# A change to a kernel

A Trainium2 kernel in raw Bass. Each change is traced through the code before it is run; then its result is given, and at the end why.

## The inputs

From the reference program:

~~~python
kernel_name = 'mk_gnn_ffn_d2_gnn_r32_d09f75'
~~~

The reference program's inputs, by name, type and shape:

~~~text
x: float32 [3125, 256]
src: int32 [50000]
dst: int32 [50000]
edge_weight: float32 [50000]
L0_gnn_W1: float32 [256, 256]
L0_gnn_W2: float32 [256, 256]
L0_ffn_gate_w: float32 [256, 8]
L0_ffn_gate_b: float32 [8]
L0_ffn_w1: float32 [8, 256, 1024]
L0_ffn_b1: float32 [8, 1024]
L0_ffn_w2: float32 [8, 1024, 256]
L0_ffn_b2: float32 [8, 256]
L1_gnn_W1: float32 [256, 256]
L1_gnn_a1_src: float32 [4, 64]
L1_gnn_a1_dst: float32 [4, 64]
L1_gnn_b1: float32 [256]
L1_gnn_ln_g: float32 [256]
L1_gnn_ln_b: float32 [256]
L1_gnn_W2: float32 [256, 256]
L1_gnn_a2_src: float32 [1, 256]
L1_gnn_a2_dst: float32 [1, 256]
L1_gnn_b2: float32 [256]
L1_ffn_W_gat: float32 [256, 16]
L1_ffn_att_src: float32 [4, 4]
L1_ffn_att_dst: float32 [4, 4]
L1_ffn_b_gat: float32 [16]
L1_ffn_ln_gamma: float32 [16]
L1_ffn_ln_beta: float32 [16]
L1_ffn_W1: float32 [4, 256, 512]
L1_ffn_b1: float32 [4, 512]
L1_ffn_W2: float32 [4, 512, 256]
L1_ffn_b2: float32 [4, 256]
L1_ffn_edge_index: int32 [2, 32768]
~~~

## The kernel

This version passes the check below. Parts that the changes do not touch are left out, as marked.

~~~python
from contextlib import ExitStack
import concourse.bass as bass
from concourse import mybir
P = 128
D = 256
N = 3125
T = 25
NP_ = T * P
TAIL = N - (T - 1) * P
U = 5
TURNS = T // U
E0 = 50000
B = 7
NBLK = 56
# ... lines 15 to 21 stand in the diff
E1 = 32768
FB = 8
FNBLK = E1 // (FB * P)
NEXP = 8
CAP = 489
HID = 1024
KEXP = 4
HID2 = 512
GH = 4
EPS = 1e-5
SLOPE = 0.2
LOOPS = 625
NEG = -1.0e30
FMAX = 3.4028234663852886e38
ALU = mybir.AluOpType
ACT = mybir.ActivationFunctionType
F32 = mybir.dt.float32
BF16 = mybir.dt.bfloat16
U16 = mybir.dt.uint16
I32 = mybir.dt.int32
U32 = mybir.dt.uint32
X_ = mybir.AxisListType.X
ds = bass.ds
class Steps:
    def __init__(self, eng, sem, start=0):
        self.eng, self.sem, self.at = eng, sem, start
    def __call__(self, ins):
        ins.then_inc(self.sem, 1)
        self.at = self.at + 1
        self.eng.wait_ge(self.sem, self.at)
class Phase:
    def __init__(self, nc, name):
        self.nc, self.name, self.ctx, self.sems = nc, name, ExitStack(), []
    def __enter__(self):
        return self
    def __exit__(self, *a):
        self.ctx.close()
        self.nc.clear_and_free_semaphores(self.sems)
        self.nc.all_engine_barrier()
    def sb(self, name, shape, dt=F32):
        return self.ctx.enter_context(self.nc.sbuf_tensor(f"{self.name}_{name}", shape, dt))
    def sem(self, name):
        self.sems.append(self.nc.alloc_semaphore(f"{self.name}_{name}"))
        return self.sems[-1]
class Memory:
    pass
def dup(ap, k):
    p, a = ap.shape
    return ap.rearrange("p (a o) -> p a o", o=1).broadcast_to([p, a, k])
def alloc(nc, ctx, m):
    def sb(name, shape, dt=F32):
        return ctx.enter_context(nc.sbuf_tensor(name, shape, dt))
    m.X = sb("X", [P, T, D])
    m.ACCX = sb("ACC", [P, T + 1, D + GH])
    m.ACC = m.ACCX[:, 0:T, :]
    m.XN = sb("XN", [P, T, D])
    m.iota = sb("iota", [P, NP_ + P])
    m.pcol = sb("pcol", [P, 1])
    m.ident = sb("ident", [P, P])
    m.upper = sb("upper", [P, P])
    m.ones = sb("ones", [P, P])
    m.pen = sb("pen", [P, 1])
    m.own = sb("own", [P, 1])
    m.src = sb("src_t", [P, NBLK, B], U32)
    m.dw = sb("dw_t", [P, NBLK, 2, B])
    m.tiles = sb("tiles", [1, TURNS2], I32)
    m.blocks = sb("blocks", [1, TURNS2], I32)
    m.cum = sb("cum", [1, AHEAD + NBLK], I32)
    m.fsrc = sb("fsrc", [P, FB, FNBLK], U32)
    m.fdst = sb("fdst", [P, FB, FNBLK], U32)
    m.flo = sb("flo", [P, FB, FNBLK])
    m.fhi = sb("fhi", [P, FB, FNBLK])
    m.mean = sb("mean", [P, T])
    m.rstd = sb("rstd", [P, T])
    m.XT = m.XN[:].rearrange("p t d -> p (t d)").rearrange("p (k n) -> p k n", k=2)
    m.vec = sb("vec", [P, 2, D])
    m.gscale = sb("gscale", [P, T])
    m.gidx = sb("gidx", [P, T], U32)
    m.gate = sb("gate", [P, T, KEXP])
    m.EDU = sb("EDU", [P, T, 2 * GH])
    m.EDB = sb("EDB", [P, T + 1, 6 * GH], BF16)
    m.W = {k: sb(f"W_{k}", [P, 2, n]) for k, n in
           (("c1", D), ("c2", D), ("g1", D + 8), ("g2", D + 2), ("gate", 8), ("gat", 24))}
    m.ps = ctx.enter_context(nc.psum_tensor("ps", [P, 8, 512], F32))
def prepare(nc, m, A):
    with Phase(nc, "prep") as f:
        raw = f.sb("raw", [NBLK, 2, ROWE], I32)
        rawf = f.sb("rawf", [NBLK, 3, ROWE])
        fraw = f.sb("fraw", [FNBLK, 2, FB * P], I32)
        frawf = f.sb("frawf", [FNBLK, 4, FB * P])
        bi = f.sb("bi", [NBLK, 2], I32)
        bf = f.sb("bf", [NBLK, 2])
        cnt = f.sb("cnt", [NBLK, 4])
# ... lines 115 to 120 stand in the diff
        s_base = f.sem("base")
        s_vis = f.sem("vis")
        s_r16 = f.sem("r16")
        s_rd = f.sem("rd")
        att = f.sb("att", [P, 4 * D + 32])
        prod = f.sb("prod", [P, 4 * D + 32])
        s_in = f.sem("in")
        s_fill = f.sem("fill")
        s_edge = f.sem("edge")
        s_iota = f.sem("iota")
        s_v = f.sem("v")
        s_tr = f.sem("tr")
        s_cp = f.sem("cp")
        s_row = f.sem("row")
        s_zero = f.sem("zero")
        full = E0 // ROWE
        rest = E0 - full * ROWE
        zrow = 15 * P
        with nc.Block() as block:
            @block.sync
            def _(sp):
                sp.dma_start(m.W["c1"][:], A["L0_gnn_W1"].rearrange("(k p) n -> p k n", p=P)).then_inc(s_in, 16)
                sp.dma_start(m.W["c2"][:], A["L0_gnn_W2"].rearrange("(k p) n -> p k n", p=P)).then_inc(s_in, 16)
                sp.dma_start(m.W["g1"][:, :, 0:D], A["L1_gnn_W1"].rearrange("(k p) n -> p k n", p=P)).then_inc(s_in, 16)
                sp.dma_start(m.W["g2"][:, :, 0:D], A["L1_gnn_W2"].rearrange("(k p) n -> p k n", p=P)).then_inc(s_in, 16)
                sp.dma_start(m.W["gate"][:], A["L0_ffn_gate_w"].rearrange("(k p) n -> p k n", p=P)).then_inc(s_in, 16)
                sp.dma_start(m.W["gat"][:, :, 0:16], A["L1_ffn_W_gat"].rearrange("(k p) n -> p k n", p=P)).then_inc(s_in, 16)
                for k, name in enumerate(("L1_gnn_a1_src", "L1_gnn_a1_dst", "L1_gnn_a2_src", "L1_gnn_a2_dst")):
                    sp.dma_start(att[:, k * D:(k + 1) * D],
                                 A[name].rearrange("a b -> (a b)").partition_broadcast(P)).then_inc(s_in, 16)
                for k, name in enumerate(("L1_ffn_att_src", "L1_ffn_att_dst")):
                    sp.dma_start(att[:, 4 * D + 16 * k:4 * D + 16 * k + 16],
                                 A[name].rearrange("a b -> (a b)").partition_broadcast(P)).then_inc(s_in, 16)
                sp.wait_ge(s_fill, 3)
                for k, name in enumerate(("src", "dst")):
                    sp.dma_start(raw[0:full, k, :], A[name][0:full * ROWE].rearrange("(b e) -> b e", e=ROWE)).then_inc(s_edge, 16)
                    sp.dma_start(raw[full:full + 1, k, 0:rest], A[name][full * ROWE:E0].rearrange("(b e) -> b e", b=1)).then_inc(s_edge, 16)
                sp.dma_start(rawf[0:full, 2, :], A["edge_weight"][0:full * ROWE].rearrange("(b e) -> b e", e=ROWE)).then_inc(s_edge, 16)
                sp.dma_start(rawf[full:full + 1, 2, 0:rest], A["edge_weight"][full * ROWE:E0].rearrange("(b e) -> b e", b=1)).then_inc(s_edge, 16)
                for k in range(2):
                    sp.dma_start(fraw[:, k, :], A["L1_ffn_edge_index"][k].rearrange("(b e) -> b e", e=FB * P)).then_inc(s_edge, 16)
                sp.wait_ge(s_in, 12 * 16)
                sp.wait_ge(s_edge, 8 * 16)
                sp.wait_ge(s_r16, 1)
                sp.dma_start(m.drows[:, :], rows16[:]).then_inc(s_rd, 16)
                sp.wait_ge(s_rd, 16)
            @block.scalar
            def _(act):
                act.wait_ge(s_fill, 4)
                act.dma_start(m.X[:, 0:T - 1, :], A["x"][0:(T - 1) * P, :].rearrange("(t p) d -> p t d", p=P)).then_inc(s_zero, 16)
                act.dma_start(m.X[0:TAIL, T - 1, :], A["x"][(T - 1) * P:N, :]).then_inc(s_zero, 16)
                act.wait_ge(s_fill, 5)
                zero = m.XN[:, 0:15, :]
                for k in range(2):
# ... lines 175 to 184 left out
            def _(v):
# ... lines 186 to 190 left out
                step = Steps(v, s_v)
# ... lines 192 to 200 left out
                for k in range(2):
                    for name, heads, base in (("g1", 4, 0), ("g2", 1, 2 * D)):
                        w = m.W[name]
# ... lines 204 to 207 left out
                    for a in range(2):
                        w = m.W["gat"]
                        step(v.tensor_tensor(prod[:, 0:16], w[:, k, 0:16], att[:, 4 * D + 16 * a:4 * D + 16 * a + 16], ALU.mult))
                        step(v.tensor_reduce(w[:, k, 16 + 4 * a:20 + 4 * a],
                                             prod[:, 0:16].rearrange("p (h c) -> p h c", h=4), X_, ALU.add))
                v.wait_ge(s_edge, 8 * 16)
                step(v.tensor_copy(rawf[:, 0:2, :], raw[:]))
                step(v.tensor_reduce(bf[:, 0:1], rawf[:, 1, :], X_, ALU.min))
                step(v.tensor_reduce(bf[:, 1:2], rawf[:, 1, :], X_, ALU.max))
                step(v.tensor_copy(bi[:], bf[:]))
                step(v.tensor_scalar(bi[:], bi[:], 7, None, ALU.logical_shift_right))
                step(v.tensor_copy(bf[:], bi[:]))
                step(v.tensor_copy(frawf[:, 0:2, :], fraw[:]))
                step(v.tensor_scalar(fraw[:, 0, :], fraw[:, 1, :], 7, None, ALU.logical_shift_right))
                step(v.tensor_scalar(fraw[:, 1, :], fraw[:, 1, :], P - 1, None, ALU.bitwise_and))
                step(v.tensor_copy(frawf[:, 2:4, :], fraw[:]))
                v.sem_inc(s_row, 1)
                v.tensor_copy(rows16[:], rawf[:, 1, :]).then_inc(s_r16, 1)
                n = 0
                for k, out in ((0, m.src[:]), (1, m.dw[:, :, 0, :]), (2, m.dw[:, :, 1, :])):
                    n += 1
                    v.wait_ge(s_tr, n)
                    v.tensor_copy(out.rearrange("p b j -> p j b"), m.ps[:, 0, 0:B * NBLK].rearrange("p (j b) -> p j b", j=B)).then_inc(s_cp, 1)
                for k, out in enumerate((m.fsrc, m.fdst, m.fhi, m.flo)):
                    n += 1
                    v.wait_ge(s_tr, n)
                    v.tensor_copy(out[:], m.ps[:, 0, 0:FB * FNBLK].rearrange("p (j b) -> p j b", j=FB)).then_inc(s_cp, 1)
                step(v.tensor_tensor(cnt[:, 0:1], bf[:, 1:2], bf[:, 0:1], ALU.subtract))
                step(v.tensor_scalar(cnt[:, 0:1], cnt[:, 0:1], 1.0, None, ALU.add))
                v.sem_inc(s_base, 1)
                v.wait_ge(s_sum, 1)
                step(v.tensor_copy(cnt[:, 1:2], m.ps[0:NBLK, 1, 0:1]))
                v.sem_inc(s_base, 1)
                step(v.tensor_tensor(cnt[:, 2:3], cnt[:, 1:2], cnt[:, 0:1], ALU.subtract))
                step(v.tensor_tensor(cnt[:, 3:4], bf[:, 0:1], cnt[:, 2:3], ALU.subtract))
                io = m.iota[0:NBLK, 0:VIS]
                step(v.tensor_scalar(inb2[:], io, cnt[:, 1:2], None, ALU.is_lt))
                step(v.scalar_tensor_tensor(out=inb[:], in0=io, scalar=cnt[:, 2:3], in1=inb2[:], op0=ALU.is_ge, op1=ALU.mult))
                v.sem_inc(s_base, 1)
                v.wait_ge(s_sum, 2)
                v.memset(m.cum[:], 0).then_inc(s_vis, 1)
                v.wait_ge(s_vis, 1)
                step(v.tensor_copy(m.cum[:, AHEAD:AHEAD + NBLK], m.ps[0:1, 1, 0:NBLK]))
                for k in range(3):
                    v.wait_ge(s_sum, 3 + k)
                    step(v.tensor_copy(seq[:, k, 1:VIS + 1].rearrange("p (a c) -> p a c", a=3), m.ps[0:1, 2:5, 0:VIS // 3]))
                    v.sem_inc(s_vis, 1)
                tl, bl, on = seq[:, 0, 1:VIS + 1], seq[:, 1, 1:VIS + 1], seq[:, 2, 1:VIS + 1]
                step(v.tensor_tensor(tl, tl, m.iota[0:1, 0:VIS], ALU.add))
                step(v.scalar_tensor_tensor(out=tl, in0=tl, scalar=-float(NONE), in1=on, op0=ALU.add, op1=ALU.mult))
                step(v.tensor_scalar(tl, tl, float(NONE), None, ALU.add))
                step(v.scalar_tensor_tensor(out=bl, in0=bl, scalar=-float(NBLK - 1), in1=on, op0=ALU.add, op1=ALU.mult))
                step(v.tensor_scalar(bl, bl, float(NBLK - 1), None, ALU.add))
                step(v.memset(seq[:, 0, 0:1], float(NONE)))
                def pick(k, at):
                    return seq[:, k, at:at + 2 * TURNS2 - 1:2]
                step(v.scalar_tensor_tensor(out=half[:, 0, :], in0=pick(0, 1), scalar=32.0, in1=pick(0, 0), op0=ALU.mult, op1=ALU.add))
                step(v.scalar_tensor_tensor(out=half[:, 0, :], in0=pick(0, 2), scalar=1024.0, in1=half[:, 0, :], op0=ALU.mult, op1=ALU.add))
# ... lines 266 to 273 stand in the diff
                n = 0
                for k in (0, 1, 2):
                    if n:
                        pe.wait_ge(s_cp, n)
                    for j in range(B):
                        last = pe.transpose(m.ps[:, 0, j * NBLK:(j + 1) * NBLK], rawf[:, k, j * P:(j + 1) * P],
                                            m.ident[0:NBLK, 0:NBLK])
                    last.then_inc(s_tr, 1)
                    n += 1
                for k in range(4):
                    pe.wait_ge(s_cp, n)
                    for j in range(FB):
                        last = pe.transpose(m.ps[:, 0, j * FNBLK:(j + 1) * FNBLK], frawf[:, k, j * P:(j + 1) * P],
                                            m.ident[0:FNBLK, 0:FNBLK])
                    last.then_inc(s_tr, 1)
                    n += 1
                pe.wait_ge(s_base, 1)
                pe.matmul(m.ps[0:NBLK, 1, 0:1], m.upper[0:NBLK, 0:NBLK], cnt[:, 0:1], start=True, stop=True).then_inc(s_sum, 1)
                pe.wait_ge(s_base, 2)
                pe.transpose(m.ps[0:1, 1, 0:NBLK], cnt[:, 1:2], m.ident[0:NBLK, 0:NBLK]).then_inc(s_sum, 1)
                pe.wait_ge(s_base, 3)
                for k, col in enumerate((cnt[:, 3:4], m.pcol[0:NBLK, 0:1], m.ones[0:NBLK, 0:1])):
                    pe.wait_ge(s_vis, k + 1)
                    for a in range(3):
                        last = pe.matmul(m.ps[0:1, 2 + a, 0:VIS // 3], col, inb[:, a * (VIS // 3):(a + 1) * (VIS // 3)],
                                         start=True, stop=True)
                    last.then_inc(s_sum, 1)
def row_moments(nc, m, name, src):
    with Phase(nc, name) as f:
        st = f.sb("st", [P, U, 6])
        mv = f.sb("mv", [P, U, 2])
        s_st = f.sem("st")
        s_mv = f.sem("mv")
        s_cp = f.sem("cp")
        s_v = f.sem("v")
        s_sq = f.sem("sq")
        s_turn = f.sem("turn")
        with nc.Block() as block:
            @block.vector
            def _(v):
                with v.Fori(0, TURNS) as i:
                    for j in range(U):
                        v.bn_stats(st[:, j, :], src[:, ds(U * i + j, 1), :]).then_inc(s_st, 1)
                    v.wait_ge(s_cp, 2 * i)
                    for j in range(U):
                        v.wait_ge(s_st, U * i + j + 1)
                        v.sem_inc(s_turn, 1)
                        v.bn_aggr(mv[:, j, :], st[:, j, :]).then_inc(s_mv, 1)
                    v.wait_ge(s_mv, U * i + U)
                    v.tensor_copy(m.mean[:, ds(U * i, U)], mv[:, :, 0]).then_inc(s_cp, 1)
                    v.tensor_scalar(m.rstd[:, ds(U * i, U)], mv[:, :, 1], EPS, None, ALU.add).then_inc(s_cp, 1)
                v.wait_ge(s_sq, 1)
                v.reciprocal(m.rstd[:], m.rstd[:]).then_inc(s_v, 1)
            @block.scalar
# ... lines 328 to 330 left out
def project(nc, m, name, kind, w, cols, heads=0, table=None, vecs=None):
    full = cols + heads
    with Phase(nc, name) as f:
# ... lines 334 to 342 left out
        s_v = f.sem("v")
# ... lines 344 to 347 left out
        with nc.Block() as block:
            @block.sync
            def _(sp):
                if table is not None:
# ... lines 352 to 358 left out
            def _(v):
                step = Steps(v, s_v)
                with v.Fori(0, TURNS) as i:
                    for j in range(U):
# ... lines 363 to 369 left out
                        src = m.X[:, ds(t, 1), :] if kind == "ln" else m.ACC[:, ds(t, 1), 0:D]
                        ins = v.tensor_scalar(xs[:, j, :], src, m.mean[:, ds(t, 1)], m.rstd[:, ds(t, 1)],
                                              ALU.subtract, ALU.mult)
                        if kind == "relu":
                            base = 3 * t
                            ins.then_inc(s_v, 1)
                            v.wait_ge(s_v, base + 1)
                            v.tensor_tensor(xs[:, j, :], xs[:, j, :], vecs[0], ALU.mult).then_inc(s_v, 1)
                            v.wait_ge(s_v, base + 2)
                            v.tensor_tensor(xs[:, j, :], xs[:, j, :], vecs[1], ALU.add).then_inc(s_v, 1)
                            v.wait_ge(s_v, base + 3)
                            ins = v.tensor_scalar(xs[:, j, :], xs[:, j, :], 0.0, None, ALU.max)
                        ins.then_inc(s_xs, 1)
            @block.scalar
            def _(act):
                act.sem_inc(s_xt, U)
                act.sem_inc(s_out, U)
                if keep_x:
                    act.sem_inc(s_keep, U)
                with act.Fori(0, TURNS) as i:
                    for j in range(U):
                        t = U * i + j
                        if keep_x:
                            act.wait_ge(s_xs, t + 1)
                            act.copy(m.XN[:, ds(t, 1), :], xs[:, j, :]).then_inc(s_keep, 1)
                        act.wait_ge(s_tr, U + t + 1)
                        act.wait_ge(s_mm, t + 1)
                        pt = p_turn(j).rearrange("p (k n) -> p k n", k=2)
                        if keep_xt:
                            act.copy(m.XT[:, :, ds(P * t, P)], pt)
                        act.copy(xt[:, j, :, :], pt).then_inc(s_xt, 1)
                    for j in range(U):
                        t = U * i + j
                        act.wait_ge(s_mm, U + t + 1)
                        if heads:
                            act.copy(m.EDU[:, ds(t, 1), 0:heads], m.ps[:, j, cols:full])
                        act.copy(m.ACC[:, ds(t, 1), 0:cols], m.ps[:, j, 0:cols]).then_inc(s_out, 1)
            @block.tensor
            def _(pe):
                pe.sem_inc(s_tr, U)
                pe.sem_inc(s_mm, U)
                with pe.Fori(0, TURNS) as i:
                    for j in range(U):
                        t = U * i + j
                        pe.wait_ge(s_xs, t + 1)
                        pe.wait_ge(s_out, t + 1)
                        for k in range(2):
                            ins = pe.transpose(p_turn(j)[:, k * P:(k + 1) * P], xs[:, j, k * P:(k + 1) * P], m.ident[:])
                        ins.then_inc(s_tr, 1)
                    for j in range(U):
                        t = U * i + j
                        pe.wait_ge(s_xt, U + t + 1)
                        for k in range(2):
                            ins = pe.matmul(m.ps[:, j, 0:full], xt[:, j, k, :], w[:, k, 0:full],
# ... lines 424 to 435 stand in the diff
def feed(sp, m, ix, s_ix, s_rows, s_ready, s_used, s_free, rows=None, s_rowsin=None, s_dready=None):
    def load(b, q, waits=True):
        if waits:
            before = sp.value_load(m.cum[0:1, ds(b - AHEAD, 1)], min_val=0, max_val=NBLK * T)
            sp.wait_ge(s_used, before + 1)
            sp.sem_inc(s_free, 1)
        sp.dma_start(ix[:, q, :], m.src[:, ds(b, 1), :]).then_inc(s_ix[q], 16)
        if rows is not None:
            sp.dma_start(rows[:, q, :], m.drows[ds(b, 1), :].rearrange("o n -> (o n)").partition_broadcast(P)).then_inc(s_rowsin[q], 16)
    def passed(turn, q):
        if rows is not None:
            sp.wait_ge(s_rowsin[q], 16 * (turn + 1))
            sp.sem_inc(s_dready, 1)
        sp.wait_ge(s_rows[q], 16 * B * (turn + 1))
        sp.sem_inc(s_ready, 1)
    for b in range(AHEAD):
        load(b, b, waits=False)
    with sp.Fori(0, NBLK // DEPTH - 1) as i:
        for q in range(DEPTH):
            load(DEPTH * i + q + AHEAD, (q + AHEAD) % DEPTH)
            passed(i, q)
    for q in range(DEPTH):
        if q + AHEAD < DEPTH:
            load(NBLK - DEPTH + q + AHEAD, q + AHEAD)
        passed(NBLK // DEPTH - 1, q)
def gather_rows(pool, G, ix, table, s_ix, s_rows, s_turn):
    with pool.Fori(0, NBLK // DEPTH) as i:
        for q in range(DEPTH):
            pool.wait_ge(s_ix[q], 16 * (i + 1))
            pool.sem_inc(s_turn, 1)
            for j in range(B):
                pool.indirect_dma_start(
                    out=G[:, q, j, :], out_offset=None, in_=table[:, :],
                    in_offset=bass.IndirectOffsetOnAxis(ap=ix[:, q, j:j + 1], axis=0),
                ).then_inc(s_rows[q], 16)
def convolve(nc, m, name, table):
    with Phase(nc, name) as f:
        G = f.sb("G", [P, DEPTH, B, D])
        ix = f.sb("ix", [P, DEPTH, B], U32)
        dw = f.sb("dw", [P, 2, 2, B])
        S = f.sb("S", [P, 2, B, P])
        s_zero = f.sem("zero")
        s_ix = [f.sem(f"ix{q}") for q in range(DEPTH)]
        s_rows = [f.sem(f"rows{q}") for q in range(DEPTH)]
        s_ready = f.sem("ready")
        s_free = f.sem("free")
        s_turn = f.sem("turn")
        s_dw = f.sem("dw")
        s_S = f.sem("S")
        s_mm = f.sem("mm")
        s_add = f.sem("add")
        with nc.Block() as block:
            @block.sync
            def _(sp):
                feed(sp, m, ix, s_ix, s_rows, s_ready, s_mm, s_free)
            @block.gpsimd
            def _(pool):
                gather_rows(pool, G, ix, table, s_ix, s_rows, s_turn)
            @block.vector
            def _(v):
                v.memset(m.ACC[:], 0.0).then_inc(s_zero, 1)
                v.wait_ge(s_zero, 1)
                v.sem_inc(s_add, 1)
                def place(n, p, t, b):
                    if n is not p:
                        v.wait_ge(s_mm, n)
                        v.wait_ge(s_S, n - 1)
                    v.tensor_copy(dw[:, p, :, :], m.dw[:, ds(b, 1), :, :].rearrange("p o a j -> p (o a) j")).then_inc(s_dw, 1)
                    v.wait_ge(s_dw, n + 1)
                    for j in range(B):
                        ins = v.tensor_scalar(S[:, p, j, :], m.iota[:, ds(P * t, P)], dw[:, p, 0, j:j + 1],
                                              dw[:, p, 1, j:j + 1], ALU.is_equal, ALU.mult)
                    ins.then_inc(s_S, 1)
                def add(n, p, t):
                    v.wait_ge(s_mm, n + 2)
                    v.wait_ge(s_add, n + 1)
                    v.tensor_tensor(m.ACCX[:, ds(t, 1), 0:D], m.ACCX[:, ds(t, 1), 0:D],
                                    m.ps[:, p:p + 1, 0:D], ALU.add).then_inc(s_add, 1)
                t, b = visit_turn(nc, v, m, 0)
                place(0, 0, t[1], b[0])
                place(1, 1, t[2], b[1])
# ... lines 517 to 527 left out
            def _(pe):
                pe.sem_inc(s_mm, 1)
                turns = visit_turns(pe, m)
                with pe.Fori(0, turns) as i:
                    t, b = visit_turn(nc, pe, m, i)
                    for p in range(2):
# ... lines 534 to 536 left out
                        for j in range(B):
                            ins = pe.matmul(m.ps[:, p, 0:D], S[:, p, j, :], G[:, ds(b[p] % DEPTH, 1), j, :],
                                            start=(j == 0), stop=(j == B - 1))
                        ins.then_inc(s_mm, 1)
def self_loops(nc, m, name, hc, H, edu_table, loops):
    with Phase(nc, name) as f:
        es = f.sb("es", [P, T, H])
# ... lines 544 to 547 left out
        s_v = f.sem("v")
# ... lines 549 to 556 left out
        with nc.Block() as block:
            @block.vector
            def _(v):
                step = Steps(v, s_v)
                step(v.tensor_copy(es[:], m.ACC[:, :, hc:hc + H]))
                step(v.tensor_scalar(es[:, T - 1, :], es[:, T - 1, :], m.pen[:, 0:1], None, ALU.add))
                v.tensor_reduce(top[:], es[:].rearrange("p t h -> p h t"), X_, ALU.max).then_inc(s_top, 1)
# ... lines 564 to 568 left out
                if edu_table is None:
                    rest = m.EDU[:, :, 0:2 * H]
                    step(v.tensor_copy(left[:], rest))
                    for k in range(3):
                        part = m.EDB[:, 0:T, 2 * H * k:2 * H * (k + 1)]
                        step(v.tensor_copy(part, left[:]))
                        if k < 2:
                            step(v.tensor_tensor(left[:], left[:], part, ALU.subtract))
# ... lines 577 to 598 left out
            def _(sp):
                sp.wait_ge(s_edu, 1)
                if edu_table is None:
# ... lines 602 to 604 left out
def edge_weights(v, act_sem, exp_sem, step, z, g_es, d_ed, d_bound):
    step(v.tensor_tensor(z, g_es, d_ed, ALU.add))
    step(v.scalar_tensor_tensor(out=z, in0=z, scalar=SLOPE, in1=z, op0=ALU.mult, op1=ALU.max))
    v.tensor_tensor(z, z, d_bound, ALU.subtract).then_inc(act_sem, 1)
def attend(nc, m, name, H, table):
    W = D + H
    with Phase(nc, name) as f:
        G = f.sb("G", [P, DEPTH, B, W])
        ix = f.sb("ix", [P, DEPTH, B], U32)
        rows = f.sb("rows", [P, DEPTH, ROWE], U16)
        M = f.sb("M", [P, 2, B, W])
        S = f.sb("S", [P, 2, B, P])
        ST = f.sb("ST", [P, 2, B, P], BF16)
        tcol = f.sb("tcol", [P, T + 1])
        eb = f.sb("eb", [P, 2, B, 2 * H])
        z = f.sb("z", [P, 2, B, H])
        s_ix = [f.sem(f"ix{q}") for q in range(DEPTH)]
        s_rows = [f.sem(f"rows{q}") for q in range(DEPTH)]
        s_rowsin = [f.sem(f"rowsin{q}") for q in range(DEPTH)]
        s_dready = f.sem("dready")
        s_ready = f.sem("ready")
        s_free = f.sem("free")
        s_turn = f.sem("turn")
        s_col = f.sem("col")
        s_ST = f.sem("ST")
        s_ed = f.sem("ed")
        s_v = f.sem("v")
        s_z = f.sem("z")
        s_w = f.sem("w")
        s_S = f.sem("S")
        s_msg = f.sem("msg")
        s_mm = f.sem("mm")
        s_add = f.sem("add")
        with nc.Block() as block:
            @block.sync
            def _(sp):
                feed(sp, m, ix, s_ix, s_rows, s_ready, s_msg, s_free, rows, s_rowsin, s_dready)
            @block.gpsimd
            def _(pool):
                gather_rows(pool, G, ix, table, s_ix, s_rows, s_turn)
            @block.scalar
            def _(act):
                turns = visit_turns(act, m)
                with act.Fori(0, turns) as i:
                    for p in range(2):
                        n = 2 * i + p
                        act.wait_ge(s_z, n + 1)
                        act.wait_ge(s_mm, n + 1)
                        act.activation(M[:, p, :, D:W], z[:, p, :, :], ACT.Exp).then_inc(s_w, 1)
            @block.vector
            def _(v):
                v.tensor_scalar(tcol[:], m.iota[:, 0:(T + 1) * P:P], m.pcol[:, 0:1], None, ALU.add).then_inc(s_col, 1)
                v.wait_ge(s_col, 1)
                v.sem_inc(s_msg, 1)
# ... lines 659 to 697 stand in the diff
                    v.tensor_tensor(m.ACCX[:, ds(t, 1), 0:W], m.ACCX[:, ds(t, 1), 0:W],
# ... lines 699 to 711 stand in the diff
            def _(pe):
                pe.sem_inc(s_mm, 2)
                def find(n, p, t):
                    pe.wait_ge(s_ST, n + 1)
                    if n is not p:
                        pe.wait_ge(s_v, 4 * n - 7)
                    for j in range(B):
                        ins = pe.matmul(m.ps[:, 2 + p, j * 6 * H:(j + 1) * 6 * H], ST[:, p, j, :],
                                        m.EDB[:, ds(t, 1), 0:6 * H], start=True, stop=True)
                    ins.then_inc(s_ed, 1)
                def sums(n, p):
                    pe.wait_ge(s_S, n + 1)
                    pe.wait_ge(s_msg, n + 2)
                    if n is not p:
                        pe.wait_ge(s_add, n)
                    for j in range(B):
                        ins = pe.matmul(m.ps[:, p, 0:W], S[:, p, j, :], M[:, p, j, :],
                                        start=(j == 0), stop=(j == B - 1))
                    ins.then_inc(s_mm, 1)
# ... lines 731 to 745 stand in the diff
        bias = f.sb("bias", [P, D])
        none = f.sb("none", [P, T, H])
        s_dma = f.sem("dma")
        s_v = f.sem("v")
        with nc.Block() as block:
            @block.sync
            def _(sp):
                sp.dma_start(bias[:], bias_ap.partition_broadcast(P)).then_inc(s_dma, 16)
                sp.wait_ge(s_dma, 16)
            @block.vector
            def _(v):
                step = Steps(v, s_v)
                den = m.ACC[:, :, D:D + H]
                a = m.ACC[:, :, 0:D]
                step(v.tensor_scalar(none[:], den, 0.0, None, ALU.is_equal))
                step(v.tensor_tensor(den, den, none[:], ALU.add))
                step(v.reciprocal(den, den))
                a4 = a.rearrange("p t (h c) -> p t h c", h=H)
                r4 = den.rearrange("p t (h o) -> p t h o", o=1).broadcast_to([P, T, H, D // H])
                step(v.tensor_tensor(a4, a4, r4, ALU.mult))
                v.wait_ge(s_dma, 16)
                step(v.tensor_tensor(a, a, bias[:].rearrange("p (o d) -> p o d", o=1).broadcast_to([P, T, D]), ALU.add))
                if to_x:
                    step(v.tensor_tensor(m.X[:], m.X[:], a, ALU.add))
def route(nc, m, A):
    with Phase(nc, "rt") as f:
        bias = f.sb("bias", [P, NEXP])
        L = f.sb("L", [P, T, NEXP])
        OH = f.sb("OH", [P, T, NEXP])
        tmp = f.sb("tmp", [P, T, NEXP])
        tot = f.sb("tot", [P, T, NEXP])
        top = f.sb("top", [P, T])
        node = f.sb("node", [P, T])
        pos = f.sb("pos", [P, T])
        ex = f.sb("ex", [P, T])
        kept = f.sb("kept", [P, T])
        a = f.sb("a", [P, T])
        idx = f.sb("idx", [P, T], U32)
        s_dma = f.sem("dma")
        s_v = f.sem("v")
        s_io = f.sem("io")
        s_l = f.sem("l")
        s_e = f.sem("e")
        s_oh = f.sem("oh")
        s_mm = f.sem("mm")
        s_idx = f.sem("idx")
        s_put = f.sem("put")
        with nc.Block() as block:
            @block.sync
            def _(sp):
                sp.dma_start(bias[:], A["L0_ffn_gate_b"].partition_broadcast(P)).then_inc(s_dma, 16)
            @block.gpsimd
            def _(pool):
                pool.iota(node[:], [[P, T]], base=NEXP * CAP, channel_multiplier=1,
# ... lines 800 to 817 left out
            def _(v):
                step = Steps(v, s_v)
                v.wait_ge(s_dma, 16)
                eb = [P, T, NEXP]
                step(v.tensor_tensor(L[:], m.ACC[:, :, 0:NEXP],
                                     bias[:].rearrange("p (o e) -> p o e", o=1).broadcast_to(eb), ALU.add))
                step(v.tensor_reduce(top[:], L[:], X_, ALU.max))
                step(v.tensor_tensor(OH[:], L[:], dup(top[:], NEXP), ALU.is_equal))
                io8 = m.iota[:, 0:NEXP].rearrange("p (o e) -> p o e", o=1).broadcast_to(eb)
# ... lines 827 to 857 left out
def experts(nc, m, A):
    FT = HID // P
    with Phase(nc, "ex") as f:
# ... lines 861 to 880 left out
        s_turn = f.sem("turn")
# ... lines 882 to 963 left out
def combine(nc, m):
    with Phase(nc, "cb") as f:
        r = f.sb("r", [P, U, D])
        r2 = f.sb("r2", [P, U, D])
        fin = f.sb("fin", [P, U, D], I32)
        s_g = [f.sem(f"g{k}") for k in range(TURNS)]
        s_v = f.sem("v")
        with nc.Block() as block:
# ... lines 972 to 978 left out
            def _(v):
                step = Steps(v, s_v)
# ... lines 981 to 993 left out
def gate_attend(nc, m):
    H, HC = GH, 16
    W = HC + H
    with Phase(nc, "ga") as f:
        G = f.sb("G", [P, 2, FB, W])
# ... lines 999 to 1006 left out
        R = f.sb("R", [P, FB, T, W])
        zz = f.sb("zz", [P, T * W])
        s_stage = f.sem("stage")
        s_rows = [f.sem(f"rows{q}") for q in range(2)]
# ... lines 1011 to 1016 left out
        s_turn = f.sem("turn")
        s_v = f.sem("v")
        s_zero = f.sem("zero")
        s_end = f.sem("end")
        with nc.Block() as block:
            @block.scalar
            def _(act):
# ... lines 1024 to 1029 left out
                def weights(b, q):
                    act.wait_ge(s_z, b + 1)
                    act.activation(G[:, q, :, HC:W], z[:], ACT.Exp).then_inc(s_w, 1)
# ... lines 1033 to 1041 left out
            def _(pool):
                with pool.Fori(0, FNBLK // 2) as i:
                    for q in range(2):
                        pool.wait_ge(s_stage, 4 * (2 * i + q) + 4)
                        pool.sem_inc(s_turn, 1)
                        for j in range(FB):
                            pool.indirect_dma_start(
                                out=G[:, q, j, :], out_offset=None, in_=m.gtable[:, :],
# ... lines 1050 to 1056 left out
            def _(v):
                v.memset(zz[:], 0.0).then_inc(s_zero, 1)
                with v.Fori(0, FNBLK // 2) as i:
                    for q in range(2):
# ... lines 1061 to 1068 left out
                        edge_weights(v, s_z, s_w, Steps(v, s_v, 2 * b), z[:], G[:, q, :, HC:W],
                                     DD[:, q, :, 0:H], DD[:, q, :, H:2 * H])
                        v.wait_ge(s_w, b + 1)
                        g4 = G[:, q, :, 0:HC].rearrange("p j (h c) -> p j h c", h=H)
                        w4 = G[:, q, :, HC:W].rearrange("p j (h o) -> p j h o", o=1).broadcast_to([P, FB, H, HC // H])
                        v.tensor_tensor(g4, g4, w4, ALU.mult).then_inc(s_m, 1)
                        v.wait_ge(s_m, b + 1)
                        v.wait_ge(s_S, 2 * b + 2)
                        for j in range(FB):
                            val = G[:, q, j:j + 1, :].broadcast_to([P, T, W])
                            v.tensor_tensor(R[:, j, :, :], dup(hot[:, j, :], W), val, ALU.mult).then_inc(s_R, 1)
            @block.tensor
            def _(pe):
                pe.sem_inc(s_mm, 2 * FB)
                pe.wait_ge(s_zero, 1)
                pe.matmul(m.ps[:, 0, 0:T * W], zz[:, 0:P], zz[:], start=True, stop=False)
                with pe.Fori(0, FNBLK // 2) as i:
                    for q in range(2):
                        b = 2 * i + q
                        for j in range(FB):
                            pe.wait_ge(s_R, FB * b + j + 1)
                            pe.matmul(m.ps[:, 0, 0:T * W], S[:, j, :], R[:, j, :, :].rearrange("p t w -> p (t w)"),
                                      start=False, stop=False).then_inc(s_mm, 1)
                pe.matmul(m.ps[:, 0, 0:T * W], zz[:, 0:P], zz[:], start=False, stop=True).then_inc(s_end, 1)
        with nc.Block() as block:
            @block.vector
            def _(v):
                a = m.ACC[:, :, 0:W]
                v.tensor_tensor(a, a, m.ps[:, 0, 0:T * W].rearrange("p (t w) -> p t w", w=W), ALU.add).then_inc(s_v, 1)
def gates(nc, m, A):
    C = 16
    with Phase(nc, "gt") as f:
# ... lines 1101 to 1113 left out
        s_v = f.sem("v")
# ... lines 1115 to 1118 left out
        with nc.Block() as block:
# ... lines 1120 to 1130 left out
            def _(v):
                step = Steps(v, s_v)
# ... lines 1133 to 1174 left out
def second_experts(nc, m, A, out):
# ... lines 1176 to 1178 left out
    with Phase(nc, "e2") as f:
# ... lines 1180 to 1196 left out
        s_turn = f.sem("turn")
# ... lines 1198 to 1300 left out
def program(nc, A, out, upto=99):
# ... lines 1302 to 1304 left out
    m.drows = nc.dram_tensor("drows", (NBLK, ROWE), U16).ap()
# ... lines 1306 to 1310 left out
    with ctx:
# ... lines 1312 to 1314 left out
        project(nc, m, "p0", "ln", m.W["c1"], D, table=m.support[0])
        convolve(nc, m, "c0", m.support[0])
        project(nc, m, "p1", "acc", m.W["c2"], D, table=m.support[1])
# ... lines 1318 to 1322 left out
        project(nc, m, "route", "ln", m.W["gate"], NEXP)
# ... lines 1324 to 1330 left out
        project(nc, m, "p2", "ln", m.W["g1"], D + 4, heads=4, table=m.atable[0])
# ... lines 1332 to 1338 left out
        project(nc, m, "p3", "relu", m.W["g2"], D + 1, heads=1, table=m.atable[1],
# ... lines 1340 to 1346 left out
        project(nc, m, "gatep", "ln", m.W["gat"], 20, heads=4, table=m.gtable)
# ... lines 1348 to 1371 left out
~~~

## The check

Each version is built for the chip and then run in the instruction-level simulator with its race detector on. The run must end, and the outputs must be finite and agree with the reference within bounds. A version can fail by a data race, a semaphore race, a deadlock, NaN or inf, wrong values, a read of memory that it has not written, or a refusal by the build. The simulator fills memory that was never written with NaN and refuses most reads of bytes that still belong to an earlier tile.

## Change 1, to the kernel above

~~~diff
--- before.py
+++ after.py
@@ -15,7 +15,7 @@
 EPAD = NBLK * B * P
 ROWE = B * P
 DEPTH = 4
-AHEAD = 2
+AHEAD = 1
 NONE = T
 VIS = NBLK * T + 4
 TURNS2 = NBLK * T // 2 + 1
@@ -115,6 +115,7 @@
         inb = f.sb("inb", [NBLK, VIS])
         inb2 = f.sb("inb2", [NBLK, VIS])
         seq = f.sb("seq", [1, 3, VIS + 1])
+        fifth = f.sb("fifth", [1, TURNS2], I32)
         half = f.sb("half", [1, 2, TURNS2])
         rows16 = f.sb("rows16", [NBLK, ROWE], U16)
         s_sum = f.sem("sum")
@@ -266,8 +267,12 @@
                 step(v.scalar_tensor_tensor(out=half[:, 0, :], in0=pick(0, 3), scalar=32768.0, in1=half[:, 0, :], op0=ALU.mult, op1=ALU.add))
                 step(v.scalar_tensor_tensor(out=half[:, 1, :], in0=pick(1, 2), scalar=64.0, in1=pick(1, 1), op0=ALU.mult, op1=ALU.add))
                 step(v.scalar_tensor_tensor(out=half[:, 1, :], in0=pick(1, 3), scalar=4096.0, in1=half[:, 1, :], op0=ALU.mult, op1=ALU.add))
+                step(v.scalar_tensor_tensor(out=half[:, 1, :], in0=pick(1, 4), scalar=262144.0, in1=half[:, 1, :], op0=ALU.mult, op1=ALU.add))
                 step(v.tensor_copy(m.tiles[:], half[:, 0, :]))
                 step(v.tensor_copy(m.blocks[:], half[:, 1, :]))
+                step(v.tensor_copy(fifth[:], pick(0, 4)))
+                step(v.tensor_scalar(fifth[:], fifth[:], 20, None, ALU.logical_shift_left))
+                step(v.tensor_tensor(m.tiles[:], m.tiles[:], fifth[:], ALU.bitwise_or))
             @block.tensor
             def _(pe):
                 pe.wait_ge(s_row, 1)
@@ -424,12 +429,12 @@
                                             start=(k == 0), stop=(k == 1))
                         ins.then_inc(s_mm, 1)
 def visit_turn(nc, eng, m, i):
-    tiles = eng.value_load(m.tiles[0:1, ds(i, 1)], min_val=0, max_val=(1 << 20) - 1)
-    blocks = eng.value_load(m.blocks[0:1, ds(i, 1)], min_val=0, max_val=(1 << 18) - 1)
+    tiles = eng.value_load(m.tiles[0:1, ds(i, 1)], min_val=0, max_val=(1 << 25) - 1)
+    blocks = eng.value_load(m.blocks[0:1, ds(i, 1)], min_val=0, max_val=(1 << 24) - 1)
     def part(packed, k, bits, top):
         return nc.s_assert_within(eng.snap(packed // (1 << bits * k) % (1 << bits)), 0, top,
                                   skip_runtime_bounds_check_because="packed from smaller values")
-    return [part(tiles, k, 5, NONE) for k in range(4)], [part(blocks, k, 6, NBLK - 1) for k in range(3)]
+    return [part(tiles, k, 5, NONE) for k in range(5)], [part(blocks, k, 6, NBLK - 1) for k in range(4)]
 def visit_turns(eng, m):
     total = eng.value_load(m.cum[0:1, AHEAD + NBLK - 1:AHEAD + NBLK], min_val=NBLK, max_val=NBLK * T)
     return eng.snap((total + 1) // 2)
@@ -659,39 +664,48 @@
                 v.sem_inc(s_add, 1)
                 def turned(n, p, t, b):
                     v.wait_ge(s_dready, b + 1)
-                    if n is not p:
-                        v.wait_ge(s_ed, n - 1)
                     v.tensor_scalar(ST[:, p, :, :].rearrange("p j e -> p (j e)"),
                                     rows[:, ds(b % DEPTH, 1), :].rearrange("p o e -> p (o e)"),
                                     tcol[:, ds(t, 1)], None, ALU.is_equal).then_inc(s_ST, 1)
-                def visit(n, p, t, b, t_next, b_next, t_last):
-                    q = b % DEPTH
+                def score1(n, p):
                     v.wait_ge(s_ed, n + 1)
                     v.tensor_reduce(eb[:, p, :, :], m.ps[:, 2 + p, 0:B * 6 * H].rearrange("p (j k c) -> p j c k", j=B, k=3),
                                     X_, ALU.add).then_inc(s_v, 1)
+                def score2(n, p, b):
                     v.wait_ge(s_v, 4 * n + 1)
                     v.wait_ge(s_ready, b + 1)
-                    es = G[:, ds(q, 1), :, D:W].rearrange("p o j h -> p (o j) h")
+                    es = G[:, ds(b % DEPTH, 1), :, D:W].rearrange("p o j h -> p (o j) h")
+                    v.tensor_tensor(z[:, p, :, :], es, eb[:, p, :, 0:H], ALU.add).then_inc(s_v, 1)
+                def score3(n, p):
+                    v.wait_ge(s_v, 4 * n + 2)
                     zp = z[:, p, :, :]
-                    v.tensor_tensor(zp, es, eb[:, p, :, 0:H], ALU.add).then_inc(s_v, 1)
-                    v.wait_ge(s_v, 4 * n + 2)
                     v.scalar_tensor_tensor(out=zp, in0=zp, scalar=SLOPE, in1=zp, op0=ALU.mult, op1=ALU.max).then_inc(s_v, 1)
+                def score4(n, p):
                     v.wait_ge(s_v, 4 * n + 3)
+                    zp = z[:, p, :, :]
                     v.tensor_tensor(zp, zp, eb[:, p, :, H:2 * H], ALU.subtract).then_inc(s_v, 1)
+                def score5(n, p):
                     v.wait_ge(s_v, 4 * n + 4)
+                    zp = z[:, p, :, :]
                     v.tensor_scalar(zp, zp, 0.0, None, ALU.min).then_inc(s_z, 1)
-                    turned(n + 1, 1 - p, t_next, b_next)
+                def visit(n, p, t, b, b_next, t_after, b_after, t_last):
+                    score1(n + 1, 1 - p)
                     v.wait_ge(s_mm, n + 1)
                     io = m.iota[:, ds(P * t, P)].rearrange("p (o c) -> p o c", o=1).broadcast_to([P, B, P])
                     dst = m.dw[:, ds(b, 1), 0:1, :].rearrange("p o a j -> p (o a j)")
                     v.tensor_tensor(S[:, p, :, :], io, dup(dst, P), ALU.is_equal).then_inc(s_S, 1)
+                    score2(n + 1, 1 - p, b_next)
+                    turned(n + 2, p, t_after, b_after)
+                    score3(n + 1, 1 - p)
                     v.wait_ge(s_w, n + 1)
-                    g4 = G[:, ds(q, 1), :, 0:D].rearrange("p o j (h c) -> p (o j) h c", h=H)
+                    g4 = G[:, ds(b % DEPTH, 1), :, 0:D].rearrange("p o j (h c) -> p (o j) h c", h=H)
                     m4 = M[:, p, :, 0:D].rearrange("p j (h c) -> p j h c", h=H)
                     w4 = M[:, p, :, D:W].rearrange("p j (h o) -> p j h o", o=1).broadcast_to([P, B, H, D // H])
                     v.tensor_tensor(m4, g4, w4, ALU.mult).then_inc(s_msg, 1)
+                    score4(n + 1, 1 - p)
                     if t_last is not None:
                         add(n - 1, 1 - p, t_last)
+                    score5(n + 1, 1 - p)
                 def add(n, p, t):
                     v.wait_ge(s_mm, n + 3)
                     v.wait_ge(s_add, n + 1)
@@ -699,13 +713,19 @@
                                     m.ps[:, p:p + 1, 0:W], ALU.add).then_inc(s_add, 1)
                 t, b = visit_turn(nc, v, m, 0)
                 turned(0, 0, t[1], b[0])
-                visit(0, 0, t[1], b[0], t[2], b[1], None)
-                visit(1, 1, t[2], b[1], t[3], b[2], t[1])
+                turned(1, 1, t[2], b[1])
+                score1(0, 0)
+                score2(0, 0, b[0])
+                score3(0, 0)
+                score4(0, 0)
+                score5(0, 0)
+                visit(0, 0, t[1], b[0], b[1], t[3], b[2], None)
+                visit(1, 1, t[2], b[1], b[2], t[4], b[3], t[1])
                 turns = visit_turns(v, m)
                 with v.Fori(1, turns) as i:
                     t, b = visit_turn(nc, v, m, i)
-                    visit(2 * i, 0, t[1], b[0], t[2], b[1], t[0])
-                    visit(2 * i + 1, 1, t[2], b[1], t[3], b[2], t[1])
+                    visit(2 * i, 0, t[1], b[0], b[1], t[3], b[2], t[0])
+                    visit(2 * i + 1, 1, t[2], b[1], b[2], t[4], b[3], t[1])
                 t, b = visit_turn(nc, v, m, turns)
                 add(2 * turns - 1, 1, t[0])
             @block.tensor
@@ -731,15 +751,16 @@
                 t, b = visit_turn(nc, pe, m, 0)
                 find(0, 0, t[1])
                 find(1, 1, t[2])
+                find(2, 0, t[3])
                 sums(0, 0)
-                find(2, 0, t[3])
+                find(3, 1, t[4])
                 sums(1, 1)
                 turns = visit_turns(pe, m)
                 with pe.Fori(1, turns) as i:
                     t, b = visit_turn(nc, pe, m, i)
-                    find(2 * i + 1, 1, t[2])
+                    find(2 * i + 2, 0, t[3])
                     sums(2 * i, 0)
-                    find(2 * i + 2, 0, t[3])
+                    find(2 * i + 3, 1, t[4])
                     sums(2 * i + 1, 1)
 def finish_attention(nc, m, name, H, bias_ap, to_x):
     with Phase(nc, name) as f:
~~~

### Trace

1. The diff, hunk by hunk.
 - `AHEAD` 2 → 1: alters `m.cum`'s size and offset, and `feed`'s preload, load index and slot.
 - `prepare`: new `fifth` [1, 701] I32.
 - `prepare`, vector: packs `pick(1, 4)` into `half[1]`, and ORs a fifth tile into `m.tiles` by integer ops.
 - `visit_turn`: 25 and 24 bit bounds, 5 tiles and 4 blocks.
 - `attend`, vector: `visit` splits into `score1..5` for n+1 and `turned` for n+2; the `s_ed` wait leaves `turned`. Touches ST, eb, z, S, M, PSUM banks 2 and 3, `s_v`, `s_z`, `s_ready`, `s_dready`.
 - `attend`, vector prologue and loop arguments.
 - `attend`, tensor: `find` runs two visits ahead of `sums`.

2. Does the space hold in `prepare`? Persistent tensors per partition:
 - X 25600, ACC 27040, XN 25600, iota 13312, three 512 B squares 1536: 93088.
 - src 1568, dw 3136, tiles and blocks 5608, cum 228, the f tensors 4096: 107724.
 - mean and rstd 200, vec 2048, gscale and gidx 200, gate 400, EDU 800, EDB 1248, W 8528, three columns 12: 121160.

 The phase: raw 7168, rawf 10752, fraw 8192, frawf 16384, inb and inb2 11232, seq 16860, fifth 2804, half 5608, rows16 1792, att and prod 8448, small ones 32: 89272. Total 210432, against about 208 KiB. That leaves about 2,400 B before small rounding; the 48 tensors rounded to 32 B would cost less than that. It fits on the printed tensors.

3. Are the picks in bounds? VIS = 1404, seq rows hold 1405, TURNS2 = 701. `pick(k, 4)` is 4:1405:2, 701 elements with last index 1404. That is written by the copy into `1:VIS+1`. In bounds.

4. Are the packed values exact? The blocks reach at most 55·262144 + 262143 = 14680063, below 2^24, so fp32 holds them. The fifth tile is at most 25; 25·2^20 does not fit fp32 together with the low bits, but `logical_shift_left` and `bitwise_or` work on raw bits, which the Trainium skill's DVE scalar and raw-bit page states are exact. The four low fields stay below 2^20. Each op sits in `step(...)`, which waits for its completion. `fifth` is written before it is shifted. The bounds (1<<25)-1 and (1<<24)-1 cover both packings.

5. What does `m.cum` hold? `cnt[:, 1:2]` is the product with `upper`; `inb` takes indices ≥ cnt2 = cnt1 − cnt0 and < cnt1. So cnt1 is the inclusive visit total, and it goes to `m.cum[:, AHEAD:AHEAD + NBLK]`. Hence cum[AHEAD + k] = C(k), the visits of blocks 0..k; the entries before are 0. `visit_turns` reads AHEAD+NBLK−1 = C(55), consistent.

6. What does `load(b)` wait for? It reads `m.cum[0:1, ds(b - AHEAD, 1)]` = C(b − 2·AHEAD). Before the change this is C(b−4), which equals b − DEPTH. After it, this is C(b−2). Slot reuse is therefore safe: with b−2 done, b−4 is done as well. But it waits for far more than the slot needs.

7. When does block b become ready? In `feed`, the loop calls `load(DEPTH * i + q + AHEAD, ...)` and then `passed(i, q)`. So `s_dready` and `s_ready` for block b come after load(b+1) on the in-order sync stream, and load(b+1) waits for C(b−1) + 1 on `s_used`. First trips: load(0) without a wait; q=0: load(1) reads cum[0]=0 and waits for 1; passed block 0. q=1: load(2) reads cum[1]=C(0) and waits for C(0)+1; only then passed block 1.

8. Does `convolve` survive that? `s_used` is `s_mm`, starting at 1. Ready for block b needs C(b−1) matmul groups done, which are exactly the groups before block b's first. The printed `place` waits on no `s_ready`. The tensor waits are left out; nothing printed forms a cycle here.

9. Does `attend` survive it? There `s_used` is `s_msg`, which starts at 1 by `v.sem_inc(s_msg, 1)` and reaches n+2 once visit n's `tensor_tensor(m4, ...)` completes. load(2) needs `s_msg` ≥ C(0)+1, so the message of visit C(0)−1, block 0's last. Which vector waits stand before that message? In visit n: `score2(n + 1, 1 - p, b_next)` waits `s_ready >= b_next+1`, and `turned(n + 2, p, t_after, b_after)` waits `s_dready >= b_after+1`. Both precede `.then_inc(s_msg, 1)`.

10. Numbers, with C(0) = 3 as an example. Visits 0, 1, 2 belong to block 0, visit 3 to block 1. Visit 1: `turned(3, 1, t[4], b[3])` waits `s_dready` ≥ 2. So far `s_msg` = 2 (visit 0). The sync engine stands in load(2) at `wait_ge(s_used, 4)`, before `passed(0, 1)`, which would give the second `s_dready`. `s_msg` 4 needs the messages of visits 1 and 2, both behind the blocked wait. Neither moves. With C(0) = 1, the prologue's `turned(1, 1, t[2], b[1])` already blocks before visit 0, since load(2) wants `s_msg` ≥ 2. With C(0) = 2, visit 0's `turned(2, ...)` blocks. With C(0) = 25, visit 23 does. Each block counts max − min + 1 ≥ 1 visits and there are 56 blocks, so every data set reaches it.

11. Could another engine raise `s_msg` or `s_dready`? `s_msg` is raised only by the vector lines printed, `s_dready` only in `passed`. Lines of the vector prologue not printed are few, and the diff context shows only `s_add` there. The cycle stands.

12. The remaining `attend` places. `find(n)` overwrites bank 2+p after `s_v` ≥ 4n−7, which is the increment of `score1(n-2)`: 4(n−2)+1. Correct. The removed `s_ed` wait: `turned(n+2)` rewrites ST[p], last read by find(n); `score1(n)` had waited `s_ed` ≥ n+1 earlier on the vector engine. Covered. z[1−p] in `score2(n+1)`: its reader, the Exp of visit n−1, was covered by `s_w` ≥ n in visit n−1. The tensor order find(2), sums(0), find(3) needs turned(2) from visit 0, whose waits before it need only find(1) and the feed. No cycle among these engines alone.

13. Weighing. The preparation, the packing, the banks and the reuse of ST, eb and z hold. The certain fault is the ring: vector waits for block 1's `s_dready`, sync waits for block 0's last `s_msg`, which lies behind that vector wait. It is met in the first `attend`, on every schedule. The forecast is a deadlock.

Verdict before the run: it deadlocks (chance of passing: 3 in 100).

### Result

The version deadlocked.

~~~text
DeadlockException: Deadlock detected!
simulate(): machine quiescent with 5 timeline(s) still parked — deadlock:
  Core 0: DVE waits for SP, SP waits for DVE.
  The program has branches, so an instruction said to be still to come may never run.
  Core 0: DVE is stuck at I-9704 (FusedRegOps, just before kernel.py:667): t2_dready (Sem112) is 1 and must be >= 2. SP I-4610 (EventSemaphore, just after kernel.py:449) adds 1 on each pass of its loop, and SP is stuck in that loop at I-4631; 7 more instructions would add to it.
  Core 0: SP is stuck at I-4631 (EventSemaphore, just before kernel.py:447): t2_msg (Sem123) is 1 and must be >= 2. DVE I-5065 (TensorTensor, kernel.py:704) would add 1, but comes 22 instructions after I-9704, where DVE is stuck; 3 more instructions would add to it.
  Core 0: PL is stuck at I-4841 (EventSemaphore, just before kernel.py:472): t2_ix2 (Sem102) is 0 and must be >= 16. SP I-4640 (DMACopy, kernel.py:447) would add 16, but comes 2 instructions after I-4631, where SP is stuck; 1 more instruction would add to it.
  Core 0: PE is stuck at I-9751 (FusedRegOps, just before kernel.py:739): t2_ST (Sem117) is 1 and must be >= 2. DVE I-4975 (TensorScalarPtr, kernel.py:667) would add 1, but comes 2 instructions after I-9704, where DVE is stuck; 4 more instructions would add to it.
  Core 0: ACT is stuck at I-4909 (EventSemaphore, just before kernel.py:658): t2_z (Sem120) is 0 and must be >= 1. DVE I-5010 (TensorScalarPtr, kernel.py:690) would add 1, but comes 9 instructions after I-9704, where DVE is stuck; 4 more instructions would add to it.
~~~

## Trying a fix

Step 10 found it, in its C(0) = 1 case: DVE needs t2_dready 2 and has 1; SP needs t2_msg 2 and has 1. Step 6 gives the faulty distance, C(b−2). A repair must wait for C(b − DEPTH), so `m.cum` needs DEPTH − AHEAD leading zeros.

~~~diff
--- before.py
+++ after.py
@@ -87,5 +87,5 @@
     m.tiles = sb("tiles", [1, TURNS2], I32)
     m.blocks = sb("blocks", [1, TURNS2], I32)
-    m.cum = sb("cum", [1, AHEAD + NBLK], I32)
+    m.cum = sb("cum", [1, DEPTH - AHEAD + NBLK], I32)
     m.fsrc = sb("fsrc", [P, FB, FNBLK], U32)
     m.fdst = sb("fdst", [P, FB, FNBLK], U32)
@@ -249,5 +249,5 @@
                 v.memset(m.cum[:], 0).then_inc(s_vis, 1)
                 v.wait_ge(s_vis, 1)
-                step(v.tensor_copy(m.cum[:, AHEAD:AHEAD + NBLK], m.ps[0:1, 1, 0:NBLK]))
+                step(v.tensor_copy(m.cum[:, DEPTH - AHEAD:DEPTH - AHEAD + NBLK], m.ps[0:1, 1, 0:NBLK]))
                 for k in range(3):
                     v.wait_ge(s_sum, 3 + k)
@@ -437,5 +437,5 @@
     return [part(tiles, k, 5, NONE) for k in range(5)], [part(blocks, k, 6, NBLK - 1) for k in range(4)]
 def visit_turns(eng, m):
-    total = eng.value_load(m.cum[0:1, AHEAD + NBLK - 1:AHEAD + NBLK], min_val=NBLK, max_val=NBLK * T)
+    total = eng.value_load(m.cum[0:1, DEPTH - AHEAD + NBLK - 1:DEPTH - AHEAD + NBLK], min_val=NBLK, max_val=NBLK * T)
     return eng.snap((total + 1) // 2)
 def feed(sp, m, ix, s_ix, s_rows, s_ready, s_used, s_free, rows=None, s_rowsin=None, s_dready=None):
~~~

`load(b + 1)` now waits for C(b−3). The last message of block b−3 lies behind `turned` two visits on, at most block b−1, whose `s_dready` precedes that load. Slot reuse still waits for the last reader in block b−3. `m.cum` grows from 228 to 236 bytes, within the same 32-byte rounding. The remaining risk is a left-out use of the old offset, or a race in the reordered scores that the deadlock hid; both look small. Chance of passing: 90 in 100.

The patched version passed the check.

The run confirms that the deadlock is gone and no second fault shows, in the simulator only, as the patched version was not run on a chip. The patch cures the fault: the slot wait stays, at its true distance of `DEPTH` blocks. It gives up nothing of the change, and `convolve`, which shares `feed`, passed with it. The forecast guessed that no left-out line uses the old offset, and the pass agrees.

## Why change 1 failed

The rule comes from the code: no wait may need an increment that lies behind itself. Before the change `load(b + 2)` waited for C(b−2), and the last message of block b−2 stood behind `turned(n + 1, ...)`, so behind block b−1 at most, whose `passed` came earlier on the sync stream. A chip would hang too, since the Trainium skill's page on hangs lists unsatisfiable semaphore waits as a cause.

The trace in hindsight. The forecast of a deadlock was right. Step 10 decided it, resting on the order found in step 7; of its cases the one with C(0) = 1 ran. The worked example with C(0) = 3 was a supposition.

Step 11 is false in "Lines of the vector prologue not printed are few": none is missing, because the diff begins right after `v.sem_inc(s_msg, 1)` and shows `v.sem_inc(s_add, 1)` next. This strengthens its conclusion. Step 8 rested on left-out tensor waits of `convolve`. The pass of the patched version shows no cycle there with the wait at C(b−4). In the failing version all five engines stopped in phase `t2`, so `c0` had likely ended by then, though the call of `attend` is left out. The space sum of step 2 recounts to 210432, and the build produced a program that ran.

To carry over. When a consumer starts waiting earlier for a block, or the prefetch distance changes, write out which completed visit the producer needs before it signals that block, and check with one-visit blocks that this visit's increment does not lie behind a wait of the consumer for that block or a later one.
